# A change to a kernel

A Trainium2 kernel in raw Bass. Each change is traced through the code before it is run; then its result is given, and at the end why.

## The inputs

From the reference program:

~~~python
kernel_name = 'mk_gnn_preln_d2_gnn_r8_6cdd21'
~~~

The reference program's inputs, by name, type and shape:

~~~text
x: float32 [6250, 128]
src: int32 [206250]
dst: int32 [206250]
L0_gnn_W1: float32 [128, 128]
L0_gnn_b1: float32 [128]
L0_gnn_W2: float32 [128, 128]
L0_gnn_b2: float32 [128]
L0_gnn_ln1_g: float32 [128]
L0_gnn_ln1_b: float32 [128]
L0_gnn_ln2_g: float32 [128]
L0_gnn_ln2_b: float32 [128]
L0_gnn_ei_w1: float32 [256, 64]
L0_gnn_ei_b1: float32 [64]
L0_gnn_ei_w2: float32 [64, 64]
L0_gnn_ei_b2: float32 [64]
L0_gnn_eu_w1: float32 [320, 128]
L0_gnn_eu_b1: float32 [128]
L0_gnn_eu_w2: float32 [128, 64]
L0_gnn_eu_b2: float32 [64]
L0_gnn_lne_g: float32 [64]
L0_gnn_lne_b: float32 [64]
L0_gnn_ew_w: float32 [64, 1]
L0_gnn_ew_b: float32 [1]
L1_gnn_W: float32 [256, 128]
L1_gnn_b: float32 [128]
~~~

## The kernel

This version passes the check below. Parts that the changes do not touch are left out, as marked.

~~~python
import concourse.bass as bass
from concourse import mybir
from contextlib import ExitStack
F32 = mybir.dt.float32
I32 = mybir.dt.int32
BF16 = mybir.dt.bfloat16
ALU = mybir.AluOpType
ACT = mybir.ActivationFunctionType
AXX = mybir.AxisListType.X
ds = bass.ds
SP = mybir.EngineType.SP
DVE = mybir.EngineType.DVE
def build(nc, x, src, dst, W1, b1, W2, b2, ln1_g, ln1_b, ln2_g, ln2_b, ei_w1, ei_b1, ei_w2, ei_b2,
          eu_w1, eu_b1, eu_w2, eu_b2, lne_g, lne_b, ew_w, ew_b, L1_W, L1_b, out):
    P = 128
    N, D = x.shape
# ... lines 17 to 21 left out
    SUB = 4
    GE = SUB * P
    U = 4
    G = -(-E // (GE * U)) * U
    STEPS = G // U
    EPAD = G * GE
    GP = STEPS
    WIN = 64
    MAXR = N // WIN + 1
    NALL = -(-(N + MAXR * WIN) // P) * P
    ED = ei_w2.shape[0]
    PR = ED + D
    K = G * SUB
    CREDIT = 4
    LN_EPS = 1e-5
    def done(i):
        return i + 1 + CREDIT
    ctx = ExitStack()
    with ctx:
        sb = lambda n, s, d=F32: ctx.enter_context(nc.sbuf_tensor(n, s, d))
        sem = lambda n: ctx.enter_context(nc.semaphore(n))
# ... lines 43 to 62 left out
        assert U * SUB * (PR + D) <= NT * D and ED + WIN == P
# ... lines 64 to 72 left out
        rel_row = rel_rows[P - WIN:P, :, :]
# ... lines 74 to 83 left out
        rel = sb("rel", [P, K])
# ... lines 85 to 89 left out
        hot = sb("hot", [P, U, SUB, WIN])
        wts = sb("wts", [P, U, SUB, 2])
# ... lines 92 to 94 left out
        v16 = sb("v16", [P, U * SUB])
# ... lines 96 to 99 left out
        uT = sb("uT", [P, 2, GE])
        base_sb = sb("base_sb", [1, G], I32)
        iota_row0 = sb("iota_row0", [P, WIN])
        iota_row = sb("iota_row", [P, WIN])
        iota_i = sb("iota_i", [P, WIN], I32)
# ... lines 105 to 124 left out
        eub1 = sb("eub1", [P, 1])
# ... lines 126 to 144 left out
        eps_ln = sb("eps_ln", [P, 1])
        pb = lambda n: ctx.enter_context(nc.psum_tensor(n, [P, 512], F32))
        pt = [pb("pt0"), pb("pt1")]
        pu = [pb("pu0"), pb("pu1")]
        pz = [pb("pz0"), pb("pz1")]
        pd = [pb("pd0"), pb("pd1")]
# ... lines 151 to 153 left out
        s_dve = sem("dve_step")
# ... lines 155 to 160 left out
        s_hot = sem("hot_ready")
        s_t = sem("t_done")
        s_relu = sem("t_relu_done")
        s_u = sem("u_done")
        s_urelu = sem("u_relu_done")
        s_z = sem("z_done")
        s_zcp = sem("z_copied")
        s_sum = sem("sum_done")
        s_acc = sem("acc_added")
# ... lines 170 to 177 left out
        s_sqrt = sem("root_done")
        s_kept = sem("weights_kept")
        all_sems = [s_load, s_store, s_pool, s_dve, s_act, s_pe, *s_idx, *sum(s_gat, []), *s_win, s_hotT, s_hot, s_t,
                    s_relu, s_u, s_urelu, s_z, s_zcp, s_sum, s_acc, s_stage, s_sig, s_sqrt, s_kept,
# ... lines 182 to 194 left out
        with nc.Block() as block:
            @block.sync
            def _(sp):
# ... lines 198 to 218 left out
                load(eub1[:, :], col(eu_b1))
# ... lines 220 to 230 left out
                load(src_pad[E:EPAD].rearrange("(o e) -> o e", o=1), rel[0:1, 0:PADE].bitcast(I32))
# ... lines 232 to 241 left out
            def _(dve):
                nc.vector.memset(x_sb[:, :, :][96:P], 0.0).then_inc(s_dve, 1)
                nc.vector.memset(rel[0:1, :].bitcast(I32), 0).then_inc(s_dve, 1)
                nc.vector.memset(rawz[0:1, :].bitcast(I32), N).then_inc(s_dve, 1)
                nc.vector.memset(acc[:, :], 0.0).then_inc(s_dve, 1)
                nc.vector.memset(wts[:, :, :, 1:2], 1.0)
                nc.vector.memset(ones[:, :], 1.0)
                nc.vector.memset(eps_ln[:, :], LN_EPS)
# ... lines 250 to 252 left out
                nc.vector.tensor_scalar(neg_p[:, :], iota_c[:, :], float(P - WIN), -1.0, ALU.add, ALU.mult)
# ... lines 254 to 256 left out
            def _(pool):
                nc.gpsimd.memset(ident[:, :], 0.0).then_inc(s_pool, 1)
                nc.gpsimd.iota(iota_ti[:, :], pattern=[[1, NT]], base=0, channel_multiplier=0).then_inc(s_pool, 1)
                nc.gpsimd.iota(iota_i[:, :], pattern=[[1, WIN]], base=0, channel_multiplier=0).then_inc(s_pool, 1)
                nc.gpsimd.iota(iota_c[:, :], pattern=[[0, 1]], base=WIN - P, channel_multiplier=1).then_inc(s_pool, 1)
# ... lines 262 to 275 left out
        with nc.Block() as block:
            @block.sync
            def _(sp):
# ... lines 279 to 293 left out
                sp.dma_start(rel[:, :].rearrange("p (g j) -> p g j", j=SUB),
# ... lines 295 to 297 left out
            def _(dve):
# ... lines 299 to 313 left out
                gs(nc.vector.tensor_scalar(gq, gq, ROUND, ROUND, ALU.add, ALU.subtract))
                gs(nc.vector.scalar_tensor_tensor(gsrc, gq, -float(NT), gsrc, ALU.mult, ALU.add))
                gs(nc.vector.tensor_scalar(gneg, gsrc, 0.0, None, ALU.is_lt))
                gs(nc.vector.scalar_tensor_tensor(gsrc, gneg, float(NT), gsrc, ALU.mult, ALU.add))
# ... lines 318 to 325 left out
                nc.vector.tensor_scalar(rounds_sb[:, 2:3], rounds_sb[:, 1:2], 1, None, ALU.add).then_inc(s_dve, 1)
                nc.vector.tensor_tensor(eib2[:, 1:2], eib2[:, 0:1], eub2[:, :], ALU.add).then_inc(s_dve, 1)
# ... lines 328 to 331 left out
                nc.vector.tensor_scalar(ewT[:, ED:P], ones[:, 0:WIN], eib2[:, 0:1], None, ALU.mult)
                nc.vector.tensor_scalar(ezT[:, ED:P], ones[:, 0:WIN], eib2[:, 1:2], None, ALU.mult)
# ... lines 334 to 343 left out
                nc.vector.tensor_tensor(zb[:, :], ewb[:, :], pt[1][:, 141:142], ALU.add)
                nc.vector.tensor_tensor(ewl[:, :], ewb[:, :], pt[1][:, 128:129], ALU.add)
# ... lines 346 to 348 left out
                nc.vector.tensor_tensor(eub1[:, :], eub1[:, :], pt[1][:, 144:145], ALU.add)
# ... lines 350 to 367 left out
        def reset_windows(clear_weights=False, clear_rows=0):
            with nc.Block() as block:
# ... lines 370 to 374 left out
                def _(dve):
                    nc.vector.tensor_copy(iota_row[:, :], iota_row0[:, :])
# ... lines 377 to 382 left out
        def next_windows(dve, link):
            link(nc.vector.tensor_scalar(iota_row[:, :], iota_row[:, :], float(WIN), None, ALU.add))
            link(nc.vector.tensor_scalar(iota_col[:, :], iota_col[:, :], float(WIN), None, ALU.add))
            link(nc.vector.tensor_scalar(base_sb[:, :], base_sb[:, :], WIN, None, ALU.add))
        def load_indices(sp, it, h, first, keep=None):
            if not first:
                keep_rows(sp, it - 1, h, keep)
            sp.dma_start(idx[:, h, :, :],
                         src_pad[ds((it * U + 2 * h) * GE, 2 * GE)].rearrange("(g p j) -> p g j", p=P, j=SUB)
                         ).then_inc(s_idx[h], 16)
        def keep_rows(sp, it, h, keep):
            for u in (2 * h, 2 * h + 1):
                for j in range(SUB):
                    sp.wait_ge(s_gat[u][j], 16 * (it + 1))
                if keep is not None:
                    sp.dma_start(kept_d[ds(it * U + u, 1), :, :].rearrange("o p (j d) -> (o p) j d", d=D),
                                 rows_gat[:, u, :, keep:keep + D]).then_inc(s_keep[u], 16)
        def gather_rows(pool, table, width, free, keep=False):
            def step(it, first):
                for u in range(U):
                    if u % 2 == 0:
                        pool.wait_ge(s_idx[u // 2], 16 * (it + 1))
                        pool.nop(nofuse=True)
                    pool.wait_ge(free, done(it * U + u - U))
                    pool.nop(nofuse=True)
                    if keep and not first:
                        pool.wait_ge(s_keep[u], 16 * it)
                        pool.nop(nofuse=True)
                    for j in range(SUB):
                        pool.indirect_dma_start(
                            out=rows_gat[:, u, j, 0:width], out_offset=None, in_=table,
                            in_offset=bass.IndirectOffsetOnAxis(ap=idx[:, u // 2, u % 2, j:j + 1], axis=0)
                        ).then_inc(s_gat[u][j], 16)
            step(0, True)
            with pool.Fori(1, STEPS) as it:
                step(it, False)
        def bases_of(eng, it):
            return nc.values_load_multi_w_load_instructions(
                base_sb[0:1, ds(it * U, U)], engines=(eng,), min_val=0, max_val=NALL - WIN)[1]
        def edge_round(update):
            width = PR if update else ED
            gtab, wtab = (tab_pr, tab_qs) if update else (tab_p, tab_q)
            used = s_u if update else s_t
            LINKS = 8
            with nc.Block() as block:
                @block.sync
                def _(sp):
                    def step(it, first):
                        firsts = bases_of(SP, it)
                        for u in range(U):
                            if u % 2 == 0:
                                load_indices(sp, it, u // 2, first, keep=width)
                            i = it * U + u
                            sp.wait_ge(used, done(i - U))
                            sp.dma_start(rel_row[:, u, :],
                                         rel_d[ds(i * GE, GE)].rearrange("(o e) -> o e", o=1)
                                         .broadcast_to([WIN, GE])).then_inc(s_win[u], 16)
                            sp.dma_start(win[P - WIN:P, u, 0:width], wtab[ds(firsts[u], WIN), :]
                                         ).then_inc(s_win[u], 16)
                    step(0, True)
                    with sp.Fori(1, STEPS) as it:
                        step(it, False)
                    for h in range(2):
                        keep_rows(sp, STEPS - 1, h, width)
                    for u in range(U):
                        sp.wait_ge(s_keep[u], 16 * STEPS)
# ... lines 449 to 452 left out
                def _(dve):
                    def hotT_of(it, u):
# ... lines 455 to 457 left out
                        nc.vector.tensor_scalar(
                            tT[P - WIN:P, u, :].rearrange("w (j p) -> w j p", p=P),
                            rel_row[:, u, :].rearrange("w (p j) -> w j p", j=SUB),
                            iota_col[P - WIN:P, 0:1], None, ALU.is_equal).then_inc(s_hotT, 1)
                    def take_z(it, u):
                        i = it * U + u
                        if update:
# ... lines 465 to 469 left out
                        else:
# ... lines 471 to 473 left out
                            nc.vector.tensor_tensor(te[:, u % 2, :, :], rows_gat[:, u, :, 0:ED], q, ALU.add
# ... lines 475 to 477 left out
                                                           te[:, u % 2, :, :].rearrange("p j f -> p (j f)"), 0.0,
                                                           wl4[:, :, :].rearrange("p j f -> p (j f)"),
                                                           ALU.max, ALU.mult).then_inc(s_relu, 1)
                            dve.wait_ge(s_relu, done(i))
                            dve.wait_ge(s_sig, done(it - 1))
                            nc.vector.tensor_reduce(zl16[:, u * SUB:(u + 1) * SUB], te[:, u % 2, :, :],
                                                    axis=AXX, op=ALU.add).then_inc(s_zcp, 1)
                    def link(it, k, ins):
                        ins.then_inc(s_dve, 1)
                        dve.wait_ge(s_dve, it * LINKS + k)
                    def variance(it):
                        me, ve, mo, vo = (st16[:, :, c] for c in (1, 2, 4, 5))
                        dve.wait_ge(s_zcp, done(it * U + U - 1))
                        link(it, 1, nc.vector.tensor_tensor(t16[:, :], me, mo, ALU.subtract))
                        link(it, 2, nc.vector.scalar_tensor_tensor(t16[:, :], t16[:, :], 0.25, t16[:, :],
                                                                   ALU.mult, ALU.mult))
                        link(it, 3, nc.vector.tensor_tensor(v16[:, :], ve, vo, ALU.add))
                        link(it, 4, nc.vector.scalar_tensor_tensor(v16[:, :], v16[:, :], 1.0 / ED, t16[:, :],
                                                                   ALU.mult, ALU.add))
                        link(it, 5, nc.vector.tensor_tensor(t16[:, :], me, mo, ALU.add))
                        dve.wait_ge(s_sig, done(it - 1))
                        link(it, 6, nc.vector.scalar_tensor_tensor(zl16[:, :], t16[:, :], hsgw[:, 0:1], zw16[:, :],
                                                                   ALU.mult, ALU.subtract))
                    def scale(it):
# ... lines 502 to 515 stand in the diff
                                              wts[:, :, :, 0].rearrange("p u j -> p (u j)")).then_inc(s_kept, 1)
                    def add(it, u, first):
                        i = it * U + u
# ... lines 519 to 552 stand in the diff
                        i = it * U + u
                        pe.wait_ge(s_relu, done(i - 2))
                        for j in range(SUB):
                            pe.wait_ge(s_gat[u][j], 16 * (it + 1))
                        pe.nop(nofuse=True)
                        for j in range(SUB):
                            nc.tensor.matmul(pt[u % 2][0:ED, j * P:(j + 1) * P], rows_gat[:, u, j, 0:ED],
                                             ident[:, :], start=(j == 0), stop=False, is_transpose=True,
                                             skip_group_check=True)
                        pe.wait_ge(s_hotT, done(i))
                        pe.nop(nofuse=True)
                        nc.tensor.matmul(pt[u % 2][0:ED, :], win[P - WIN:P, u, 0:ED], tT[P - WIN:P, u, :],
                                         start=False, stop=True, skip_group_check=True).then_inc(s_t, 1)
                        if update:
                            pe.wait_ge(s_urelu, done(i - 2))
                            for j in range(SUB):
                                nc.tensor.matmul(pu[u % 2][:, j * P:(j + 1) * P], rows_gat[:, u, j, ED:PR],
                                                 ident[:, :], start=(j == 0), stop=False, is_transpose=True,
                                                 skip_group_check=True)
                    def u_of(it, u):
                        i = it * U + u
                        pe.wait_ge(s_relu, done(i))
                        nc.tensor.matmul(pu[u % 2][:, :], win[:, u, ED:PR], tT[:, u, :],
                                         start=False, stop=True, skip_group_check=True).then_inc(s_u, 1)
                    def z_of(it, u):
                        i = it * U + u
                        pe.wait_ge(s_urelu if update else s_relu, done(i))
                        pe.wait_ge(s_zcp, done(i - 2))
                        for j in range(SUB):
                            if update:
                                o = pz[u % 2][:, j * (ED + 1):(j + 1) * (ED + 1)]
                                nc.tensor.matmul(o, tT[:, u, j * P:(j + 1) * P], wz[:, :], start=True, stop=False)
                                last = nc.tensor.matmul(o, uT[:, u % 2, j * P:(j + 1) * P], wv[:, :],
                                                        start=False, stop=True)
                            else:
                                last = nc.tensor.matmul(pz[u % 2][:, j:j + 1], tT[:, u, j * P:(j + 1) * P],
                                                        wl[:, :], start=True, stop=True)
                        last.then_inc(s_z, 1)
                    def degree_of(it, u):
# ... lines 592 to 600 stand in the diff
                        i = it * U + u
                        pe.wait_ge(s_hotT, done(i))
                        pe.wait_ge(s_zcp, done(i - 2))
                        for j in range(SUB):
                            pe.wait_ge(s_gat[u][j], 16 * (it + 1))
                        pe.nop(nofuse=True)
                        for j in range(SUB):
                            last = nc.tensor.matmul(pz[u % 2][:, j * ED:(j + 1) * ED], tT[P - WIN:P, u, j * P:(j + 1) * P],
                                                    win[P - WIN:P, u, 0:ED], start=True, stop=True)
# ... lines 610 to 627 stand in the diff
                        t_of(0, 0)
                        u_of(0, 0)
                    step(0, True, False)
                    with pe.Fori(1, STEPS - 1) as it:
                        step(it, False, False)
                    step(STEPS - 1, False, True)
                    for u in range(U):
                        degree_of(STEPS - 1, u)
                @block.scalar
# ... lines 637 to 646 stand in the diff
                        act.wait_ge(s_kept, done(it - 1))
                        act.wait_ge(s_sum, done(it * U - 1))
                        nc.scalar.activation(wts[:, :, :, 0], zl16[:, :].rearrange("p (u j) -> p u j", u=U),
                                             ACT.Sigmoid, bias=(zb if update else ewl)[:, 0:1],
                                             scale=-1.0 if update else 1.0).then_inc(s_sig, 1)
                    def relus(it, u):
                        i = it * U + u
                        act.wait_ge(s_t, done(i))
# ... lines 655 to 674 stand in the diff
                @block.vector
                def _(dve):
                    link = chain(dve, s_dve)
                    link(nc.vector.tensor_scalar(tmpb[:, :], rel[:, :], iota_row[:, 0:1], None, ALU.is_ge))
                    link(nc.vector.scalar_tensor_tensor(tmpb[:, :], rel[:, :], iota_row[:, WIN - 1:WIN], tmpb[:, :],
                                                        ALU.is_le, ALU.mult))
                    link(nc.vector.tensor_tensor(tmpb[:, :], tmpb[:, :], rawz[:, :], ALU.mult))
                    link(nc.vector.tensor_tensor(ew[:, :], ew[:, :], tmpb[:, :], ALU.add))
                    next_windows(dve, link)
            end_stage()
        def sum_kept_round():
            bank = [pt[0], pt[1], pu[0], pu[1]]
            def look_at(u, j):
                b_ = (pz, pd)[j // 2][u % 2]
                return b_[:, (j % 2) * 3 * NT:(j % 2 + 1) * 3 * NT]
            with nc.Block() as block:
                @block.sync
                def _(sp):
                    with sp.Fori(0, STEPS) as it:
                        for u in range(U):
                            i = it * U + u
                            sp.wait_ge(s_sq, done(i - U))
                            sp.dma_start(srcp_row[:, u, :],
                                         srcp_d[ds(i * GE, GE)].rearrange("(o e) -> o e", o=1)
                                         .broadcast_to([P, GE])).then_inc(s_win[u], 16)
                            sp.wait_ge(s_sum, done(i - U))
                            sp.dma_start(rows_kept[:, u, :], kept_d[ds(i, 1), :, :].rearrange("o p f -> (o p) f")
                                         ).then_inc(s_gat[u][0], 16)
                @block.scalar
                def _(act):
                    act.preload_act_table(ACT.Relu)
                    act.sem_inc(s_sq, CREDIT)
                    act.sem_inc(s_oh, CREDIT)
                    with act.Fori(0, STEPS) as it:
                        for u in range(U):
                            i = it * U + u
                            act.wait_ge(s_win[u], 16 * (it + 1))
                            act.wait_ge(s_oh, done(i - 1))
                            nc.scalar.activation(dist[:, 0, :], srcp_row[:, u, :], ACT.Square,
                                                 bias=neg_p[:, 0:1]).then_inc(s_sq, 1)
                            act.wait_ge(s_sq, done(i))
                            act.wait_ge(s_look, done(i - 2))
                            nc.scalar.activation(hotp[:, u % 2, :], dist[:, 0, :], ACT.Relu,
                                                 bias=1.0, scale=-1.0).then_inc(s_oh, 1)
                @block.tensor
                def _(pe):
                    pe.sem_inc(s_sum, CREDIT)
                    pe.sem_inc(s_look, CREDIT)
                    def look(it, u):
                        i = it * U + u
                        pe.wait_ge(s_oh, done(i))
                        pe.wait_ge(s_pick, done(i - 2))
                        v = hotp[:, u % 2, :].rearrange("n (p j) -> n j p", j=SUB)
                        for j in range(SUB):
                            last = nc.tensor.matmul(look_at(u, j), v[:, j, :],
                                                    dinv3[:, :, :].rearrange("p k t -> p (k t)"),
                                                    start=True, stop=True)
                        last.then_inc(s_look, 1)
# ... lines 733 to 740 stand in the diff
                            for j in range(SUB):
# ... lines 742 to 749 stand in the diff
                @block.vector
# ... lines 751 to 757 stand in the diff
                        for j in range(SUB):
                            last = nc.vector.scalar_tensor_tensor(
                                junk[:, j, :], iota_t[:, :, :].rearrange("p k t -> p (k t)"),
# ... lines 761 to 769 stand in the diff
                            last = nc.vector.tensor_scalar(hot[:, u, j, :], iota_row[:, :],
                                                           rel[:, ds(i * SUB + j, 1)], wr[:, u, j:j + 1],
                                                           ALU.is_equal, ALU.mult)
                        last.then_inc(s_hot, 1)
                    def add(it, u, first):
                        i = it * U + u
                        a = acc[:, ds(first, WIN)]
                        dve.wait_ge(s_sum, done(i))
                        dve.wait_ge(s_acc, done(i - 1))
                        nc.vector.tensor_tensor(a, a, bank[u][:, 0:WIN], ALU.add).then_inc(s_acc, 1)
                    def step(it, last):
# ... lines 781 to 790 stand in the diff
            end_stage()
            with nc.Block() as block:
                @block.vector
                def _(dve):
                    next_windows(dve, chain(dve, s_dve))
            end_stage()
        def sum_round():
            bank = [pt[0], pt[1], pu[0], pu[1]]
            with nc.Block() as block:
                @block.sync
                def _(sp):
                    for h in range(2):
                        load_indices(sp, 0, h, True)
                    with sp.Fori(1, STEPS) as it:
                        for h in range(2):
                            load_indices(sp, it, h, False)
                @block.gpsimd
                def _(pool):
                    gather_rows(pool, tab_h, D, s_sum)
                @block.vector
                def _(dve):
                    dve.sem_inc(s_hot, CREDIT)
                    dve.sem_inc(s_acc, CREDIT)
                    def hot_of(it, u):
                        i = it * U + u
                        dve.wait_ge(s_sum, done(i - U))
                        for j in range(SUB):
                            k = i * SUB + j
                            last = nc.vector.tensor_scalar(hot[:, u, j, :], iota_row[:, :], rel[:, ds(k, 1)],
                                                           None, ALU.is_equal)
                        last.then_inc(s_hot, 1)
                    def add(it, u, first):
                        i = it * U + u
                        a = acc[:, ds(first, WIN)]
                        dve.wait_ge(s_sum, done(i))
                        dve.wait_ge(s_acc, done(i - 1))
                        nc.vector.tensor_tensor(a, a, bank[u][:, 0:WIN], ALU.add).then_inc(s_acc, 1)
                    def step(it, last):
                        firsts = bases_of(DVE, it)
                        for u in range(U):
                            if not (last and u >= U - 2):
                                hot_of(it + (u + 2) // U, (u + 2) % U)
                            add(it, u, firsts[u])
                    hot_of(0, 0)
                    hot_of(0, 1)
                    with dve.Fori(0, STEPS - 1) as it:
                        step(it, False)
                    step(STEPS - 1, True)
                @block.tensor
                def _(pe):
                    pe.sem_inc(s_sum, CREDIT)
                    with pe.Fori(0, STEPS) as it:
                        for u in range(U):
                            i = it * U + u
                            pe.wait_ge(s_hot, done(i))
                            pe.wait_ge(s_acc, done(i - U))
                            for j in range(SUB):
                                pe.wait_ge(s_gat[u][j], 16 * (it + 1))
                                last = nc.tensor.matmul(bank[u][:, 0:WIN], rows_gat[:, u, j, 0:D], hot[:, u, j, :],
                                                        start=(j == 0), stop=(j == SUB - 1))
                            last.then_inc(s_sum, 1)
# ... lines 852 to 861 left out
        def layernorm_steps(dve, act_name, link, v, scratch):
            link(nc.vector.tensor_reduce(s1[:, :], v, axis=AXX, op=ALU.add))
# ... lines 864 to 866 left out
            link(nc.vector.tensor_reduce(s2[:, :], scratch, axis=AXX, op=ALU.add))
        def layernorm(v, scratch, gain=None, shift=None, relu_to=None, before=None, add_to=None):
            with nc.Block() as block:
                @block.vector
                def _(dve):
# ... lines 872 to 878 left out
                    if gain is not None:
                        link(nc.vector.tensor_tensor(v, v, bc_f(gain), ALU.mult))
                        link(nc.vector.tensor_tensor(v, v, bc_f(shift), ALU.add))
                    if add_to is not None:
                        link(nc.vector.tensor_tensor(add_to, add_to, v, ALU.add))
# ... lines 884 to 886 left out
                def _(act):
                    act.wait_ge(s_dve, len(before or ()) + 5)
                    nc.scalar.activation(s2[:, :], s2[:, :], ACT.Sqrt, bias=eps_ln[:, 0:1],
                                         scale=1.0 / D).then_inc(s_act, 1)
            end_stage()
        def transpose_project(source, weight=None, width=D, into=None, add=False, to_acc=False):
            with nc.Block() as block:
                @block.tensor
                def _(pe):
                    pe.sem_inc(s_pe, CREDIT)
                    def one(t, par):
# ... lines 898 to 900 left out
                        if not to_acc:
                            pe.wait_ge(s_dve, done(t))
                            pe.wait_ge(s_act, done(t - 2))
                            nc.tensor.matmul(pu[par][:, 0:width], hT[:, par, :], weight, start=True,
                                             stop=True).then_inc(s_u, 1)
                    with pe.Fori(0, NT // 2) as q:
# ... lines 907 to 911 left out
                def _(dve):
                    dve.sem_inc(s_dve, CREDIT)
                    def one(t, par):
                        dve.wait_ge(s_pe, done(t))
                        if to_acc:
                            nc.vector.tensor_copy(acc[:, 0:NPAD].rearrange("f (p t) -> f t p", t=NT)[:, ds(t, 1), :],
                                                  pt[par][:, 0:P].unsqueeze(1)).then_inc(s_dve, 1)
                        else:
                            dve.wait_ge(s_u, done(t - 2))
                            nc.vector.tensor_copy(hT[:, par, :], pt[par][:, 0:P]).then_inc(s_dve, 1)
                    if not to_acc:
                        dve.sem_inc(s_u, CREDIT)
                    with dve.Fori(0, NT // 2) as q:
# ... lines 925 to 929 left out
                def _(act):
# ... lines 931 to 933 left out
                    def fetch(t, par):
                        act.wait_ge(s_pe, done(t - 2))
                        act.nop(nofuse=True)
                        nc.scalar.activation(stage[:, par, :].unsqueeze(1), source[:, ds(t, 1), :],
                                             ACT.Copy).then_inc(s_stage, 1)
                    def take(t, par):
                        if not to_acc:
                            act.wait_ge(s_u, done(t))
                            act.nop(nofuse=True)
                            nc.scalar.activation(into[:, ds(t, 1), 0:width], pu[par][:, 0:width].unsqueeze(1),
                                                 ACT.Copy).then_inc(s_act, 1)
                    fetch(0, 0)
                    with act.Fori(0, NT // 2) as q:
# ... lines 947 to 952 left out
        def project_acc(weight, into):
            with nc.Block() as block:
                @block.tensor
                def _(pe):
# ... lines 957 to 962 left out
                    with pe.Fori(0, NT // 2) as q:
# ... lines 964 to 968 left out
                def _(dve):
                    dve.sem_inc(s_stage, CREDIT)
                    def one(t, par):
                        dve.wait_ge(s_pe, done(t - 2))
                        nc.vector.tensor_copy(stage[:, par, :].unsqueeze(1),
                                              acc[:, 0:NPAD].rearrange("f (p t) -> f t p", t=NT)[:, ds(t, 1), :]
                                              ).then_inc(s_stage, 1)
                    with dve.Fori(0, NT // 2) as q:
# ... lines 977 to 981 left out
                def _(act):
                    act.sem_inc(s_act, CREDIT)
                    act.preload_act_table(ACT.Copy)
                    def one(t, par):
                        act.wait_ge(s_pe, done(t))
                        act.nop(nofuse=True)
                        nc.scalar.activation(into[:, ds(t, 1), :], pt[par][:, 0:D].unsqueeze(1),
                                             ACT.Copy).then_inc(s_act, 1)
                    with act.Fori(0, NT // 2) as q:
# ... lines 991 to 1003 left out
        def degrees():
            with nc.Block() as block:
# ... lines 1006 to 1027 left out
                def _(act):
                    act.wait_ge(s_load, 32)
                    nc.scalar.activation(dinv[:, :], dinv[:, :], ACT.Sqrt, bias=1.0).then_inc(s_act, 1)
            end_stage()
        def gcn(weight, bias, gain, shift):
# ... lines 1033 to 1035 left out
            with nc.Fori(0, rounds):
                sum_kept_round()
            project_acc(weight, h_sb)
            with nc.Block() as block:
                @block.vector
                def _(dve):
                    link = chain(dve, s_dve)
                    link(nc.vector.tensor_tensor(h_sb[:, :, :], h_sb[:, :, :], bc_t(dinv), ALU.mult))
                    link(nc.vector.tensor_tensor(h_sb[:, :, :], h_sb[:, :, :], bc_f(bias), ALU.add))
# ... lines 1045 to 1060 left out
        with nc.Block() as block:
            @block.vector
            def _(dve):
                nc.vector.tensor_tensor(big[:, :, 0:ED], big[:, :, 0:ED],
                                        eib1_row[:, :].unsqueeze(1).broadcast_to([P, NT, ED]), ALU.add)
# ... lines 1066 to 1068 left out
        with nc.Fori(0, rounds):
# ... lines 1070 to 1077 left out
        with nc.Fori(0, rounds):
# ... lines 1079 to 1081 left out
        layernorm(H, big, before=[lambda: nc.vector.tensor_copy(H, x_sb[:, :, :])], relu_to=H)
        store_tables((tab_h, H))
        reset_windows(clear_rows=P)
        with nc.Fori(0, rounds):
            sum_round()
        project_acc(l1b[:, :], big)
        with nc.Block() as block:
            @block.vector
            def _(dve):
                link = chain(dve, s_dve)
                link(nc.vector.tensor_tensor(big, big, bc_t(cinv), ALU.mult))
                link(nc.vector.tensor_tensor(big, big, bc_f(6), ALU.add))
        end_stage()
        transpose_project(h_sb, l1a[:, :], into=h_sb)
        with nc.Block() as block:
            @block.vector
            def _(dve):
                link = chain(dve, s_dve)
                link(nc.vector.tensor_tensor(big, big, H, ALU.add))
                link(nc.vector.tensor_tensor(H, big, big, ALU.mult))
                link(nc.vector.tensor_reduce(s1[:, :], H, axis=AXX, op=ALU.add))
# ... lines 1103 to 1106 left out
                link(nc.vector.scalar_tensor_tensor(x_sb[:, :, :], big, 0.0, x_sb[:, :, :], ALU.max, ALU.add))
            @block.scalar
            def _(act):
                act.wait_ge(s_dve, 3)
                nc.scalar.activation(s1[:, :], s1[:, :], ACT.Sqrt).then_inc(s_act, 1)
# ... lines 1112 to 1138 left out
~~~

## The check

Each version is built for the chip and then run in the instruction-level simulator with its race detector on. The run must end, and the outputs must be finite and agree with the reference within bounds. A version can fail by a data race, a semaphore race, a deadlock, NaN or inf, wrong values, a read of memory that it has not written, or a refusal by the build. The simulator fills memory that was never written with NaN and refuses most reads of bytes that still belong to an earlier tile.

## Change 1, to the kernel above

~~~diff
--- before.py
+++ after.py
@@ -502,14 +502,13 @@
                         dve.wait_ge(s_sqrt, it + 1)
                         link(it, 7, nc.vector.reciprocal(v16[:, :], v16[:, :]))
                         link(it, 8, nc.vector.tensor_tensor(zl16[:, :], zl16[:, :], v16[:, :], ALU.mult))
-                    def hots_of(it):
-                        for u in range(U):
-                            i = it * U + u
-                            dve.wait_ge(s_sum, done(i - U))
-                            for j in range(SUB):
-                                last = nc.vector.tensor_scalar(hot[:, u, j, :], iota_row[:, :],
-                                                               rel[:, ds(i * SUB + j, 1)], None, ALU.is_equal)
-                            last.then_inc(s_hot, 1)
+                    def hot_of(it, u):
+                        i = it * U + u
+                        dve.wait_ge(s_sum, done(i - U))
+                        for j in range(SUB):
+                            last = nc.vector.tensor_scalar(hot[:, u, j, :], iota_row[:, :],
+                                                           rel[:, ds(i * SUB + j, 1)], None, ALU.is_equal)
+                        last.then_inc(s_hot, 1)
                     def keep_weights(it):
                         dve.wait_ge(s_sig, done(it))
                         nc.vector.tensor_copy(rawz[:, ds(it * U * SUB, U * SUB)],
@@ -519,34 +518,42 @@
                         a = acc[0:2, ds(first, WIN)]
                         dve.wait_ge(s_sum, done(i))
                         dve.wait_ge(s_acc, done(i - 1))
-                        nc.vector.tensor_tensor(a, a, pd[u % 2][0:2, 0:WIN], ALU.add).then_inc(s_acc, 1)
-                    def step(it, first, last):
-                        if not first:
-                            keep_weights(it - 1)
-                            firsts = bases_of(DVE, it - 1)
+                        nc.vector.tensor_tensor(a, a, pd[u % 2][0:2, u // 2 * WIN:(u // 2 + 1) * WIN],
+                                                ALU.add).then_inc(s_acc, 1)
+                    def step(it, behind, last):
+                        if behind > 1:
+                            keep_weights(it - 2)
+                            firsts = bases_of(DVE, it - 2)
                         for u in range(U):
                             if not (last and u >= U - 2):
                                 hotT_of(it + (u + 2) // U, (u + 2) % U)
                             take_z(it, u)
-                            if not first:
-                                add(it - 1, u, firsts[u])
+                            if behind > 1:
+                                add(it - 2, u, firsts[u])
+                            if behind > 0:
+                                hot_of(it - 1, u)
+                                if update and u == 1:
+                                    scale(it - 1)
                         if update:
                             variance(it)
-                        hots_of(it)
-                        if update:
-                            scale(it)
                     for s_ in (s_hotT, s_zcp, s_hot, s_kept, s_acc) + (() if update else (s_t, s_relu)):
                         dve.sem_inc(s_, CREDIT)
                     hotT_of(0, 0)
                     hotT_of(0, 1)
-                    step(0, True, False)
-                    with dve.Fori(1, STEPS - 1) as it:
-                        step(it, False, False)
-                    step(STEPS - 1, False, True)
-                    keep_weights(STEPS - 1)
-                    firsts = bases_of(DVE, STEPS - 1)
-                    for u in range(U):
-                        add(STEPS - 1, u, firsts[u])
+                    step(0, 0, False)
+                    step(1, 1, False)
+                    with dve.Fori(2, STEPS - 1) as it:
+                        step(it, 2, False)
+                    step(STEPS - 1, 2, True)
+                    if update:
+                        scale(STEPS - 1)
+                    for it in (STEPS - 2, STEPS - 1):
+                        keep_weights(it)
+                        firsts = bases_of(DVE, it)
+                        for u in range(U):
+                            add(it, u, firsts[u])
+                            if it < STEPS - 1:
+                                hot_of(it + 1, u)
                 @block.tensor
                 def _(pe):
                     def t_of(it, u):
@@ -592,9 +599,9 @@
                         i = it * U + u
                         pe.wait_ge(s_sig, done(it))
                         pe.wait_ge(s_hot, done(i))
-                        pe.wait_ge(s_acc, done(i - 2))
+                        pe.wait_ge(s_acc, done(i - U))
                         for j in range(SUB):
-                            last = nc.tensor.matmul(pd[u % 2][0:2, 0:WIN], wts[:, u, j, :], hot[:, u, j, :],
+                            last = nc.tensor.matmul(pd[u % 2][0:2, u // 2 * WIN:(u // 2 + 1) * WIN], wts[:, u, j, :], hot[:, u, j, :],
                                                     start=(j == 0), stop=(j == SUB - 1))
                         last.then_inc(s_sum, 1)
                     def q_of(it, u):
@@ -610,18 +617,17 @@
                         last.then_inc(s_z, 1)
                     def step(it, first, last):
                         for u in range(U):
-                            if not update:
+                            if update:
+                                if not (last and u == U - 1):
+                                    t_of(it + (u + 1) // U, (u + 1) % U)
+                                z_of(it, u)
+                                if not (last and u == U - 1):
+                                    u_of(it + (u + 1) // U, (u + 1) % U)
+                            else:
                                 q_of(it, u)
-                                if not first:
-                                    degree_of(it - 1, u)
-                                continue
-                            if not (last and u == U - 1):
-                                t_of(it + (u + 1) // U, (u + 1) % U)
-                            z_of(it, u)
-                            if not first:
+                        if not first:
+                            for u in range(U):
                                 degree_of(it - 1, u)
-                            if not (last and u == U - 1):
-                                u_of(it + (u + 1) // U, (u + 1) % U)
                     for s_ in (s_z, s_sum) + ((s_t, s_u) if update else ()):
                         pe.sem_inc(s_, CREDIT)
                     if update:
@@ -637,10 +643,11 @@
                 def _(act):
                     for s_ in (s_sig,) + ((s_relu, s_urelu) if update else ()):
                         act.sem_inc(s_, CREDIT)
+                    def root_of(it):
+                        act.wait_ge(s_dve, it * LINKS + 4)
+                        nc.scalar.activation(v16[:, :], v16[:, :], ACT.Sqrt, bias=eps_ln[:, 0:1]).then_inc(s_sqrt, 1)
                     def weights_of(it):
                         if update:
-                            act.wait_ge(s_dve, it * LINKS + 4)
-                            nc.scalar.activation(v16[:, :], v16[:, :], ACT.Sqrt, bias=eps_ln[:, 0:1]).then_inc(s_sqrt, 1)
                             act.wait_ge(s_dve, it * LINKS + 8)
                         else:
                             act.wait_ge(s_zcp, done(it * U + U - 1))
@@ -655,20 +662,23 @@
                         act.wait_ge(s_z, done(i - 2))
                         nc.scalar.activation(tT[0:ED, u, :], pt[u % 2][0:ED, :], ACT.Relu,
                                              bias=eib1[:, 0:1]).then_inc(s_relu, 1)
-                        if True:
-                            act.wait_ge(s_u, done(i))
-                            nc.scalar.activation(uT[:, u % 2, :], pu[u % 2][:, :], ACT.Relu,
-                                                 bias=eub1[:, 0:1]).then_inc(s_urelu, 1)
+                        act.wait_ge(s_u, done(i))
+                        nc.scalar.activation(uT[:, u % 2, :], pu[u % 2][:, :], ACT.Relu,
+                                             bias=eub1[:, 0:1]).then_inc(s_urelu, 1)
                     def step(it, first):
                         for u in range(U):
                             if update:
                                 relus(it, u)
-                            if u == 0 and not first:
+                            if update and u == 0 and not first:
+                                root_of(it - 1)
+                            if u == 2 and not first:
                                 weights_of(it - 1)
                     act.preload_act_table(ACT.Sigmoid)
                     step(0, True)
                     with act.Fori(1, STEPS) as it:
                         step(it, False)
+                    if update:
+                        root_of(STEPS - 1)
                     weights_of(STEPS - 1)
             end_stage()
             with nc.Block() as block:
@@ -733,8 +743,8 @@
                     def step(it, last):
                         for u in range(U):
                             i = it * U + u
-                            if not (last and u >= U - 2):
-                                look(it + (u + 2) // U, (u + 2) % U)
+                            if not (last and u >= U - 3):
+                                look(it + (u + 3) // U, (u + 3) % U)
                             pe.wait_ge(s_hot, done(i))
                             pe.wait_ge(s_acc, done(i - U))
                             pe.wait_ge(s_gat[u][0], 16 * (it + 1))
@@ -742,8 +752,8 @@
                                 mm = nc.tensor.matmul(bank[u][:, 0:WIN], rows_kept[:, u, j * D:(j + 1) * D],
                                                       hot[:, u, j, :], start=(j == 0), stop=(j == SUB - 1))
                             mm.then_inc(s_sum, 1)
-                    look(0, 0)
-                    look(0, 1)
+                    for u in range(3):
+                        look(0, u)
                     with pe.Fori(0, STEPS - 1) as it:
                         step(it, False)
                     step(STEPS - 1, True)
@@ -751,7 +761,7 @@
                 def _(dve):
                     for s_ in (s_hot, s_acc, s_pick, s_w):
                         dve.sem_inc(s_, CREDIT)
-                    def hot_of(it, u):
+                    def pick(it, u):
                         i = it * U + u
                         dve.wait_ge(s_look, done(i))
                         dve.wait_ge(s_w, done(i - U))
@@ -761,9 +771,13 @@
                                 srct[:, ds(i * SUB + j, 1)], look_at(u, j), ALU.is_equal, ALU.mult,
                                 accum_out=wd[:, u, j:j + 1])
                         last.then_inc(s_pick, 1)
+                    def weigh(it, u):
+                        i = it * U + u
                         dve.wait_ge(s_pick, done(i))
                         nc.vector.tensor_tensor(wr[:, u, :], wd[:, u, :], ew[:, ds(i * SUB, SUB)],
                                                 ALU.mult).then_inc(s_w, 1)
+                    def hot_of(it, u):
+                        i = it * U + u
                         dve.wait_ge(s_w, done(i))
                         dve.wait_ge(s_sum, done(i - U))
                         for j in range(SUB):
@@ -781,10 +795,17 @@
                         firsts = bases_of(DVE, it)
                         for u in range(U):
                             if not (last and u >= U - 2):
+                                weigh(it + (u + 2) // U, (u + 2) % U)
+                            if not (last and u >= U - 3):
+                                pick(it + (u + 3) // U, (u + 3) % U)
+                            if not (last and u >= U - 2):
                                 hot_of(it + (u + 2) // U, (u + 2) % U)
                             add(it, u, firsts[u])
-                    hot_of(0, 0)
-                    hot_of(0, 1)
+                    pick(0, 0)
+                    for u in range(2):
+                        weigh(0, u)
+                        pick(0, u + 1)
+                        hot_of(0, u)
                     with dve.Fori(0, STEPS - 1) as it:
                         step(it, False)
                     step(STEPS - 1, True)
~~~

### Trace

1. Hunks in order.
- DVE, `edge_round`: `hots_of` becomes per-group `hot_of(it, u)`; touches `hot`, `s_sum`, `s_hot`.
- DVE `add`: reads `pd[u % 2]` at columns `u // 2 * WIN`; `step` runs `keep_weights` and `add` two steps behind, `hot_of` and `scale` one behind; new tail.
- PE `degree_of`: waits `s_acc` at `done(i - U)` instead of `done(i - 2)`; writes the same new columns.
- PE `step`: all four `degree_of(it - 1, u)` move after the `u` loop.
- ACT: the Sqrt on `v16` becomes `root_of` at `u == 0`; `weights_of` moves to `u == 2`.
- PE, `sum_kept_round`: `look` runs three ahead.
- DVE, `sum_kept_round`: `hot_of` splits into `pick` (three ahead), `weigh` and `hot_of` (two ahead).

2. Counting. `done(i) = i + 5`; each credited semaphore starts at 4, so `done(i)` is met once item `i` has incremented, and at once for `i < 0`. `pd[0]` and `pd[1]` are each `[P, 512]` fp32, 2 KiB a partition, one bank each. With `WIN = 64`: group u=0 uses `pd[0]` columns 0-63, u=1 `pd[1]` 0-63, u=2 `pd[0]` 64-127, u=3 `pd[1]` 64-127. All lie inside the tensor, on partitions 0-1. TensorE writes and VectorE reads of PSUM are legal operands.

3. Is the edge round free of a cycle? The first edge round is taken with `update` false (`tab_p`); the calls are left out. PE order: q0-3, q4-7, deg0-3, q8-11, deg4-7. DVE step 1: for u, hotT, `take_z(4+u)`, `hot_of(0, u)`. DVE step 2: `keep_weights(0)`, then for u, hotT, `take_z(8+u)`, `add(0, u)`, `hot_of(1, u)`.
- deg0 needs `s_sig >= 5` (`weights_of(0)`, which needs `s_zcp >= 8`, from `take_z(3)` in step 0), `s_hot >= 5` (step 1) and `s_acc >= 1`. All met.
- q8 needs `s_zcp` done(6) from step 1 and hotT8, issued at step 1, u=2.
- `hot_of(1, 0)` needs `s_sum` done(0), from deg0.
- deg4 needs `s_acc` done(0), from step 2, and `weights_of(1)`, which needs `s_kept` done(0) (start of step 2) and `s_sum` done(3).
- The reduce in `take_z(4)` waits `s_sig` done(0), which needs only step 0.
The waits inside `hotT_of` are left out. On the printed lines no cycle forms.

4. With `update` true. ACT step 1: relus4, `root_of(0)` (`s_dve >= 4`, from `variance(0)`), relus5, relus6, `weights_of(0)` (`s_dve >= 8`). `scale(0)` sits after `take_z(5)`, which needs z5, which needs relus5: issued before `weights_of(0)`. `take_z(7)` comes after `scale(0)`. `variance(1)` follows `scale(0)`, so links count 1-8, 9-16 in order, and its write of `v16` follows link 8. Its write of `zl16` is behind `dve.wait_ge(s_sig, done(it - 1))`. The tail gives `root_of(STEPS-1)`, `scale(STEPS-1)`, `weights_of(STEPS-1)`; the last needs `s_kept` done(STEPS-2), issued after `scale` on DVE without waiting on it. This side holds.

5. Same-byte reuse. deg(i) rewrites the columns of deg(i-4); `pe.wait_ge(s_acc, done(i - U))` puts it after `add(i - 4)`. `hot[:, u]` is rewritten behind `s_sum` done(i-U). `wts` is rewritten behind `s_kept` and `s_sum >= done(it * U - 1)`. `start=(j == 0)` on deg2 clears the written-bits of the bank that holds deg0's sum; the Trainium skill, "PSUM — Partial Sum Buffer", states that only bits are cleared and data stay readable, and that matmuls complete in program order, so deg0's group is closed by then. The values survive.

6. Same-bank overlap: can DVE read `pd[0]` columns 0-63 while PE writes columns 64-127? Before the change `done(i - 2)` made deg2 wait for add0. Now:
- add0 waits `s_sum >= 5` (deg0 done) and `s_acc >= 4`, and before that `take_z(8)`, which needs q8's product. PE issues q8 after deg3, and matmuls complete in order, so add0 and add1 follow deg2 and deg3, provided the left-out lines of `take_z` hold the `s_z` wait. First trip closed on that condition.
- deg4 (`pd[0]`, columns 0-63) waits `s_acc >= done(0) = 5`, `s_hot >= done(4)` and `s_sig >= done(1)`. `hot_of(1, 0)` follows add0 on DVE. add2 (`pd[0]`, columns 64-127) comes two groups later on DVE, after `take_z(10)`.
- PE reaches deg4 after q11, which waits `s_zcp >= done(9)` and `s_hotT >= done(11)`. DVE order in step 2: hotT10, tz8, add0, hot4, hotT11, tz9, add1, hot5, hotT12, tz10, add2. So q11 is released by tz9, before add2 is issued.
- `s_sig` done(1) comes from `weights_of(1)`: `s_zcp` done(7), `s_kept` done(0), `s_sum` done(3). None follows add2.
Nothing makes deg4 wait for add2, and add2 waits only `s_sum >= 7`, long met. PE writes `pd[0]` partitions 0-1 while DVE may read the other columns of `pd[0]` on those partitions.

7. Does `update` true close it? There PE reaches deg4 after t12, z11 and u12. z11 waits `s_zcp` done(9); t12 waits `s_hotT` done(12), issued before tz10 and add2. `weights_of(1)` waits `s_dve >= 16`, from `scale(1)` at u=1 of step 2, also before add2. The gap stays. Likewise deg5 on `pd[1]` waits hot5 and add1 but not add3. It recurs every middle trip. In the tail, with S = STEPS, DVE runs add(S-2, 0), hot(S-1, 0), add, hot, add(S-2, 2) back to back, and deg(S-1, 0) is released by the first pair, so it starts close to add(S-2, 2). The same skill page states that two engines on one bank and quadrant collide even at disjoint columns, with wrong reads, and that the guard must be by bank, not by address.

8. `sum_kept_round`, briefly. PE order: look0-2, then look3, sum0, look4, sum1. DVE order: pick0, weigh0, pick1, hot0, weigh1, pick2, hot1, then weigh2, pick3, hot2, add0.
- look(n) waits `s_pick` done(n-2); banks go by `u % 2`, so `pz[u % 2]` and `pd[u % 2]` are free of pick(n-2), and pick(n-1) uses the other pair.
- look3 needs pick1 (prologue); look4 needs pick2; sum0 needs hot0. pick3 needs look3, ahead of sum0. add0 needs sum0. No cycle.
- ACT's `hotp` write waits `s_look` done(i-2); the `srcp_row` load of group 4 follows SP's wait on `s_sum` only for group 3's `done(-1)`, and group 5's follows sum0, while look5 comes after sum1.
- `wd[:, u]` rewrite waits `s_w` done(i-U). `wr[:, u]` is rewritten by weigh(i) after hot(i-4); add(i-4) waited `s_sum` done(i-4), which follows `s_hot`. `junk` is rewritten by pick(n+1) after weigh(n)'s wait on `s_pick`.
- Last trip: looks and picks stop at u=0 (group 4S-1), weigh and hot at u=1. Counts match.

9. Weighing. No new operand or space points to a refusal, no cycle was found, and same-byte accesses are guarded. The one open fault is step 6: `degree_of` writing one half of a `pd` bank while `add` reads the other half, with no semaphore between them, first at deg4 against add2 in the first edge round. The missing order lies in the waits themselves, though an actual overlap in time depends on the schedule. The forecast is a PSUM bank conflict reported as a data race.

Verdict before the run: it fails with a data race (chance of passing: 17 in 100).

### Result

The version failed with a data race.

~~~text
PsumBankConflict: PSUM bank conflict (core 0): PE WRITE(pd0) and the earlier DVE READ(pd0) both use PSUM bank 6, partitions 0-31, and nothing orders them: the earlier instruction is DVE instruction #195 and engine PE is only synchronized with DVE instructions through #185.
Prior Instruction I-1402 : DVE TensorTensor out=[dt.float32@acc_set:R[DVE_tmp_1405][[12544, 2], [1, 64]]] in=[dt.float32@acc_set:R[DVE_tmp_1405][[12544, 2], [1, 64]], dt.float32@pd0_set+64:[[512, 2], [1, 64]]] op=AluOpType.add  update:S[acc_added]++1
Current Instruction I-1902 :  PE Matmult wait:S[acc_added]>=R[PE_tmp_1899] out=[dt.float32@pd0_set:[[512, 2], [1, 64]]] in=[dt.float32@hot_set:[[1024, 128], [1, 64]], dt.float32@wts_set:[[32, 128], [1, 2]]] start_tensor_calc=True stop_tensor_calc=False tile_size=(128, 32) tile_position=(0, 0) 
~~~

## Trying a fix

Step 6: PE's `pd0` write, synchronized through DVE #185, misses #195, the `+64` read. `degree_of` needs all previous-step adds. In the tail, `add` also needs the whole step's products, because group 2 writes group 0's bank; `done(i - 2)` on PE would deadlock there.

~~~diff
--- before.py
+++ after.py
@@ -517,5 +517,5 @@
                         i = it * U + u
                         a = acc[0:2, ds(first, WIN)]
-                        dve.wait_ge(s_sum, done(i))
+                        dve.wait_ge(s_sum, done(it * U + U - 1))
                         dve.wait_ge(s_acc, done(i - 1))
                         nc.vector.tensor_tensor(a, a, pd[u % 2][0:2, u // 2 * WIN:(u // 2 + 1) * WIN],
@@ -600,5 +600,5 @@
                         pe.wait_ge(s_sig, done(it))
                         pe.wait_ge(s_hot, done(i))
-                        pe.wait_ge(s_acc, done(i - U))
+                        pe.wait_ge(s_acc, done(it * U - 1))
                         for j in range(SUB):
                             last = nc.tensor.matmul(pd[u % 2][0:2, u // 2 * WIN:(u // 2 + 1) * WIN], wts[:, u, j, :], hot[:, u, j, :],
~~~

The four products of a step now follow all adds of the step before, and its adds follow all four products, so the `pd` banks alternate between engines. The new waits could deadlock, but add3 needs only z or q products that PE issues before deg4, and the tail's `hot_of(STEPS - 1, u)` needs only earlier sums. The left-out waits in `hotT_of` and `take_z`, and the unexecuted `sum_kept_round`, remain the main risk. Chance of passing: 86 in 100.

The patched version passed the check.

The pass confirms in the simulator that the two waits remove the conflict; the patched version was not run on a chip. It cures the fault with slightly more order than needed: group 0 shares a bank with group 2, so waiting for add3 gives up an overlap across `pd` banks. `done(i - 2)` alone would deadlock at deg2, before the tail: deg2 would wait for add0, which follows `take_z(8)` on DVE, and in the `update` false round `take_z(8)` waits through `weights_of(1)` for deg3. "needs only z or q products" is false: add3 also needs deg3. No run tested either edit alone.

## Why change 1 failed

The Trainium skill, "PSUM — Partial Sum Buffer", gives the rule: two engines must not touch one bank × quadrant unordered, even at disjoint columns. Before the change each `pd` bank held one group at a time, and `pe.wait_ge(s_acc, done(i - 2))` put each group's matmuls after the read of the bank's previous group. On a chip the run would go wrong whenever the two overlap in time, since that page reports an error status and wrong read data (not run).

The trace in hindsight. Step 6 decided it, and its order of events holds, though "add2 waits only `s_sum >= 7`" leaves out the wait for `s_acc` done(1), which DVE itself counts. Steps 3, 4 and 6 rested on left-out waits in `hotT_of` and `take_z`; step 3 assumed that the `update` false round runs first, which the message does not say. Step 7's `pd[1]` and tail cases are the same fault; the patched version closes them with the same `s_acc` wait. Its pass, with `sum_kept_round` unchanged, bears out step 8 in the simulator only. In the `update` false round the printed lines already order add0 after deg2, without the left-out `s_z` wait: `take_z(8)` waits `s_sig` done(1), and `weights_of(1)` waits `s_sum` done(3). The trace missed the other direction in the tail: add(S-2, 0) waits for deg(S-2, 0) but not for deg(S-2, 2), which writes the same bank and does not wait for that add. The same holds one step later, for add(S-1, 0) and deg(S-1, 2). The `s_sum` line of the patched version closes both pairs.

To carry over. When a change places two results at different columns of one PSUM bank in the same 32-partition quadrant, check that every two accesses to that bank and quadrant by different engines are ordered by waits, in both directions, and not only those to the same columns.
